# A change to a kernel

A Trainium2 kernel in raw Bass. Each change is traced through the code before it is run; then its result is given, and at the end why.

## The inputs

The reference program's inputs, by name, type and shape:

~~~text
x: float32 [1250, 768]
src: int32 [20000]
dst: int32 [20000]
edge_type_3: int32 [20000]
L0_gnn_W_fc: float32 [64, 64]
L0_gnn_attn_l: float32 [12, 64]
L0_gnn_attn_r: float32 [12, 64]
L0_gnn_W_res: float32 [64, 64]
L0_ffn_router_w: float32 [8, 768]
L0_ffn_w1: float32 [8, 768, 384]
L0_ffn_b1: float32 [8, 384]
L0_ffn_w2: float32 [8, 384, 768]
L0_ffn_b2: float32 [8, 768]
L1_gnn_W1: float32 [3, 768, 768]
L1_gnn_q1: float32 [768, 4]
L1_gnn_k1: float32 [768, 4]
L1_gnn_b1: float32 [768]
L1_gnn_W2: float32 [3, 768, 768]
L1_gnn_q2: float32 [768, 1]
L1_gnn_k2: float32 [768, 1]
L1_gnn_b2: float32 [768]
L1_ffn_g1: float32 [768]
L1_ffn_b1: float32 [768]
L1_ffn_g2: float32 [768]
L1_ffn_b2: float32 [768]
L1_ffn_Wr: float32 [768]
L1_ffn_br: float32 []
L1_ffn_Wq: float32 [768, 768]
L1_ffn_bq: float32 [768]
L1_ffn_Wk: float32 [768, 768]
L1_ffn_bk: float32 [768]
L1_ffn_Wv: float32 [768, 768]
L1_ffn_bv: float32 [768]
L1_ffn_Wo: float32 [768, 768]
L1_ffn_bo: float32 [768]
L1_ffn_Wm: float32 [768, 768]
L1_ffn_bm: float32 [768]
L1_ffn_W1: float32 [768, 384]
L1_ffn_bf1: float32 [384]
L1_ffn_W2: float32 [384, 768]
L1_ffn_bf2: float32 [768]
~~~

## The kernel

This version passes the check below. Parts that the changes do not touch are left out, as marked.

~~~python
from contextlib import ExitStack
import numpy as np
import concourse.bass as bass
from concourse import mybir
F32 = mybir.dt.float32
BF16 = mybir.dt.bfloat16
U16 = mybir.dt.uint16
I32 = mybir.dt.int32
FR = mybir.dt.float32r
ALU = mybir.AluOpType
ACT = mybir.ActivationFunctionType
AX_X = mybir.AxisListType.X
N = 1250
D = 768
E = 20000
R = 3
TP = 125
NT = N // TP
# ... lines 19 to 26 left out
FAR = -1.0e30
# ... lines 28 to 37 left out
    def sb(self, name, shape, dt=F32):
        return self.ctx.enter_context(self.nc.sbuf_tensor(name, shape, dt))
    def ps(self, name, shape):
        return self.ctx.enter_context(self.nc.psum_tensor(name, shape, F32))
    def sem(self, name):
        handle = self.nc.alloc_semaphore(name, self.g.semaphore_ids[self.g.semaphores_used])
        self.g.semaphores_used += 1
        self.g.semaphores_live += 1
        self.ctx.callback(self.give_back, handle)
        return handle
# ... lines 48 to 69 left out
        block = s.block()
        @block.gpsimd
        def _(pool):
            pool.memset(g.ident[:, :], 0.0).then_inc(ident_zero, 1)
            pool.wait_ge(ident_zero, 1)
            pool.affine_select(out=g.ident[:, :], in_=g.ident[:, :], compare_op=ALU.not_equal, fill=1.0,
                               base=0, pattern=[[-1, 128]], channel_multiplier=1).then_inc(ident_done, 1)
            pool.wait_ge(ident_done, 1)
# ... lines 78 to 80 left out
        sb, sem = s.sb, s.sem
# ... lines 82 to 127 left out
        block = s.block()
# ... lines 129 to 177 left out
        def _(pool):
            pool.iota(number[:, :], [[1, KEYS]], base=0, channel_multiplier=0).then_inc(numbers, 1)
            pool.iota(tile_no[:, :], [[1, ET]], base=-ET, channel_multiplier=0,
                      allow_small_or_imprecise_dtypes=True).then_inc(numbers, 1)
            pool.iota(first_key[:, :], [[0, 1]], base=0, channel_multiplier=TP,
                      allow_small_or_imprecise_dtypes=True).then_inc(numbers, 1)
            pool.iota(end_key[:, :], [[0, 1]], base=TP, channel_multiplier=TP,
                      allow_small_or_imprecise_dtypes=True).then_inc(numbers, 1)
            pool.memset(srcT[:, ET:ET + 1], -1.0).then_inc(numbers, 1)
            pool.memset(keyT[:, ET:ET + 1], -1.0).then_inc(numbers, 1)
            pool.memset(zeros[:, :], 0.0).then_inc(numbers, 1)
            pool.memset(ranges[:, 2 * KT:2 * KT + 2], 1).then_inc(numbers, 1)
# ... lines 190 to 304 left out
def normalize(g, tag, src, dst, dstT, gamma=None, beta=None, eps=1e-5, keep_in=None):
    with ExitStack() as ctx:
# ... lines 307 to 318 left out
        block = s.block()
        @block.sync
        def _(sp):
            if gamma is not None:
                for i, v in enumerate((gamma, beta)):
                    sp.dma_start(affine[:, i, :], rows_of(v, P, 0, D)).then_inc(affine_in, 16)
            if keep_in is not None:
                for a, b in SPLIT:
                    sp.dma_start(keep_in[a:b, :, :], src[a:b, :, :]).then_inc(kept, 16)
                sp.wait_ge(kept, 32)
# ... lines 329 to 358 left out
        def _(act):
            act.wait_ge(inv_done, 1)
            act.activation(std_inv[:, :], inv[:, :], ACT.Sqrt).then_inc(root_done, 1)
            if dstT is not None:
                for t in range(NT):
                    act.wait_ge(turned, t + 1)
                    for j in range(2):
                        act.activation(dstT[:, 3 * j:3 * j + 3, t * TP:(t + 1) * TP],
                                       banks[t % 2][j][:, 0:3 * TP].rearrange("p (c t) -> p c t", t=TP),
                                       ACT.Copy).then_inc(copied, 1)
                act.wait_ge(copied, 2 * NT)
        if dstT is not None:
            @block.tensor
            def _(pe):
                for t in range(NT):
                    pe.wait_ge(rows_done, t + 1)
                    if t >= 2:
                        pe.wait_ge(copied, 2 * (t - 1))
                    turn_tile(pe, g, banks[t % 2], dst, t, turned)
def merge_edges(g):
    with ExitStack() as ctx:
# ... lines 380 to 382 left out
        masks_in, merged, summed = s.sems("masks_in", 4), s.sem("masks_merged"), s.sem("counts_summed")
        v_chain, saved = s.sem("merge_vc"), s.sem("counts_saved")
        block = s.block()
        @block.scalar
        def _(act):
            for t in range(NT):
                act.wait_ge(summed, t + 1)
                for a, b in SPLIT:
                    act.dma_start(g.counts_dram[a:b, t, :], g.counts[a:b, t, :]).then_inc(saved, 16)
            act.wait_ge(saved, 32 * NT)
        @block.sync
        def _(sp):
            for t in range(NT):
                if t >= 4:
                    sp.wait_ge(merged, t - 3)
                sp.dma_start(masks_all[t % 4][:, :, :], g.far_dram[t * TP * R:(t * TP + P) * R, :]
                             .rearrange("(d r) s -> d r s", r=R)).then_inc(masks_in[t % 4], 16)
        @block.vector
        def _(dve):
            link = chain(dve, v_chain)
            for t in range(NT):
                dve.wait_ge(masks_in[t % 4], t // 4 * 16 + 16)
                link(dve.tensor_tensor(g.far_u[:, t, :], masks[t % 4][:, 0, :], masks[t % 4][:, 1, :], op=ALU.max))
                dve.tensor_tensor(g.far_u[:, t, :], g.far_u[:, t, :], masks[t % 4][:, 2, :],
                                  op=ALU.max).then_inc(merged, 1)
                by_rel = g.counts[:, t, :].rearrange("p (d r) -> p r d", r=R)
                link(dve.tensor_tensor(g.counts_u[:, t, :], by_rel[:, 0, :], by_rel[:, 1, :], op=ALU.add))
                dve.tensor_tensor(g.counts_u[:, t, :], g.counts_u[:, t, :], by_rel[:, 2, :],
                                  op=ALU.add).then_inc(summed, 1)
            dve.wait_ge(merged, NT)
            dve.wait_ge(summed, NT)
def project_gat(g, hT, w_fc, w_res, attn_l, attn_r, ft, res, ks, qd):
    H, DH = 12, 64
    with ExitStack() as ctx:
# ... lines 417 to 431 left out
        block = s.block()
        @block.sync
        def _(sp):
            for i, w in enumerate((w_fc, w_res)):
                for k in range(2):
                    sp.dma_start(w2[:, i, k * DH:(k + 1) * DH], w).then_inc(w_in, 16)
            for i, a in enumerate((attn_l, attn_r)):
                sp.dma_start(attn[i * H:(i + 1) * H, :], a).then_inc(w_in, 16)
        @block.gpsimd
        def _(pool):
            pool.memset(pair[:, :, :], 0.0).then_inc(zeroed, 1)
            pool.memset(score_w[:, :, :, :], 0.0).then_inc(zeroed, 1)
            pool.memset(ft[:, :, :, DH:DH + 1], 1.0).then_inc(zeroed, 1)
        @block.vector
        def _(dve):
# ... lines 447 to 460 left out
            for t in range(NT):
                dve.wait_ge(made, t + 1)
                dve.tensor_copy(ks[:, t, :], score_ps[t % 2][0:TP, 0:H])
# ... lines 464 to 486 left out
        def _(act):
            for t in range(NT):
                act.wait_ge(made, t + 1)
                act.activation(res[:, t, :].rearrange("p (c e) -> p c e", c=KC), chunks[t % 2][:, :, 1, :], ACT.Copy)
                act.activation(ft[:, t, :, 0:DH].rearrange("p (c k) e -> p c k e", k=2),
                               chunks[t % 2][:, :, 0, :].rearrange("p c (k e) -> p c k e", k=2),
# ... lines 493 to 499 stand in the diff
    RB = len(row)
    MB = 4
    with ExitStack() as ctx:
        s = Scope(g, ctx)
        least_all = s.sb(f"{tag}_least", [P, CH])
# ... lines 505 to 510 left out
        junk = junk or [s.sb(f"{tag}_junk{i}", [TP, N])[:, :] for i in range(2)]
# ... lines 512 to 514 left out
        tile, weights = score_of or (None, None)
# ... lines 516 to 521 left out
        junked, v_chain, low_scaled = s.sem(f"{tag}_junked"), s.sem(f"{tag}_vc"), s.sem(f"{tag}_low_scaled")
        other = beside(s) if beside else None
        block = s.block()
        @block.tensor
        def _(pe):
            if score_of:
                if in_parts:
                    pe.wait_ge(weights_split, 2)
                for t in range(NT):
                    out = score_ps[:, t * 2 * CH:(t + 1) * 2 * CH]
                    for c in range(KC):
                        if in_parts:
                            last = three(pe, out, tile(c, t), [x[:, c, :] for x in weight_parts], c == 0, c == KC - 1)
                        else:
                            last = pe.matmul(out, tile(c, t)[0], weights[:, c, :, :, :].rearrange("p i r h -> p (i r h)"),
# ... lines 537 to 539 left out
            for t in range(NT):
                last = pe.transpose(turn_ps[:, t // 4, (t % 4) * TP:(t % 4 + 1) * TP], ks[:, t, :],
# ... lines 542 to 547 left out
            def _(pool):
                other.pool(pool)
        @block.scalar
        def _(act):
            if other:
                other.load(act)
            act.wait_ge(turned, 1)
            act.activation(rowsT[:, 0:8 * TP].rearrange("p (a b) -> p a b", a=2), turn_ps[:, 0:2, 0:4 * TP],
# ... lines 556 to 564 stand in the diff
                if m >= MB:
                    sp.wait_ge(junked, (m - MB + 1) * group)
                sp.dma_start(mask[m % MB][:, :], mask_of(m // NT, m % NT)).then_inc(mask_in[m % MB], 16)
            def load_rows(n):
                if n >= RB:
                    sp.wait_ge(junked, (n - RB + 1) * NT * group)
# ... lines 571 to 593 left out
        def _(dve):
            link = chain(dve, v_chain)
            if in_parts:
                flat = weights[:, :, :, :, :].rearrange("p c i r h -> p c (i r h)")
# ... lines 598 to 601 left out
            if score_of:
# ... lines 603 to 605 left out
                dve.tensor_copy(ks[:, :, :], parts[:, :, 1, :]).then_inc(scores_out, 1)
            dve.wait_ge(copied, 2)
            dve.tensor_reduce(out=low[:, :], in_=rowsT[:, :], op=ALU.min, axis=AX_X).then_inc(low_done, 1)
            for n in range(NG):
                dve.wait_ge(row_in[n % RB], n // RB * 16 + 16)
                for t in range(NT):
# ... lines 612 to 614 left out
                    for k in range(group):
# ... lines 616 to 620 left out
                        dve.tensor_tensor_reduce(out=junk[i % 2], in0=far, in1=row[n % RB][0:TP, k, :],
                                                 scale=1.0, scalar=3 * FAR, op0=ALU.add, op1=ALU.max,
# ... lines 623 to 628 left out
            link(dve.scalar_tensor_tensor(out=leaky[:, :, :], in0=most[:, :, :], scalar=0.2, in1=most[:, :, :],
                                          op0=ALU.mult, op1=ALU.max))
# ... lines 631 to 634 left out
            for r in range(rels):
                at = slice(r * heads, (r + 1) * heads)
                link(dve.tensor_tensor(shifted[:, :, 0, at], qd[:, :, at], top[:, :, :], op=ALU.subtract))
                link(dve.scalar_tensor_tensor(out=shifted[:, :, 1, at], in0=qd[:, :, at], scalar=0.2,
                                              in1=top[:, :, :], op0=ALU.mult, op1=ALU.subtract))
class RelationWeights:
    def __init__(self, s, g, layers, weights):
        self.g, self.layers, self.weights = g, layers, weights
# ... lines 643 to 650 left out
        self.steps = [(n, r, c) for n in range(len(layers)) for r in range(R) for c in range(KC)]
# ... lines 652 to 664 left out
    def tensor(self, pe):
        pe.wait_ge(self.qk_in, 32 * len(self.layers))
# ... lines 667 to 687 left out
    def scalar(self, act):
        for i in range(len(self.steps)):
# ... lines 690 to 696 left out
            if (i + 1) % (R * KC) == 0:
                n = i // (R * KC)
                H = self.weights[n].shape[4]
# ... lines 700 to 709 left out
        self.g, self.hT, self.w, self.b, self.bias = g, hT, w, b, bias
# ... lines 711 to 762 left out
class WideRelationValues:
    HALF = D // 2
    def __init__(self, s, g, tag, parts, w, b, bias, stage):
        self.g, self.parts, self.w, self.b, self.bias, self.stage = g, parts, w, b, bias, stage
# ... lines 767 to 770 left out
        self.raw_in, self.high, self.low = s.sems(f"{tag}_raw_in", 2), s.sem(f"{tag}_high"), s.sem(f"{tag}_low")
# ... lines 772 to 808 left out
    def scalar(self, act):
# ... lines 810 to 820 left out
        steps = len(self.halves) * NT
# ... lines 822 to 841 left out
def attend(g, tag, heads, width, span, ks, ks_low, shifted, finish):
    CH = ks.shape[2]
# ... lines 844 to 847 left out
    W = span * TP
    steps = [(u, r, t) for u in range(len(units)) for t in range(NT) for r in range(rels)]
    per_unit = NT * rels
    with ExitStack() as ctx:
        s = Scope(g, ctx)
        rows_all = [s.sb(f"{tag}_rows{i}", [P, rels, 2, W]) for i in range(2)]
        rows = [x[0:TP, :, :, :] for x in rows_all]
        shiftedT = rows[1][0:2 * CH, :, :, :].rearrange("p r i w -> p (r i w)")[:, 0:N]
        high = [s.sb(f"{tag}_high{i}", [TP, W]) for i in range(5)]
        lowb = [s.sb(f"{tag}_lowb{i}", [TP, W]) for i in range(4)]
        HB, LB = len(high), len(lowb)
        wts = high
# ... lines 860 to 864 left out
        rows_in = s.sems(f"{tag}_rows_in", 2)
        exp_done, max_done, wts_done, wts_used = (s.sem(f"{tag}_{n}") for n in ("exp", "max", "wts", "wts_used"))
# ... lines 867 to 872 left out
        block = s.block()
# ... lines 874 to 879 left out
        def _(pe):
# ... lines 881 to 885 left out
            for i, (u, r, t) in enumerate(steps):
# ... lines 887 to 894 left out
                pe.wait_ge(wts_done, i + 1)
# ... lines 896 to 900 left out
        def _(act):
            act.wait_ge(turned, 1)
            act.activation(shiftedT[:, 0:8 * TP].rearrange("p (a b) -> p a b", a=2), turn_ps2[:, 0:2, 0:4 * TP],
                           ACT.Copy).then_inc(copied, 1)
            act.activation(shiftedT[:, 8 * TP:N], turn_ps2[:, 2, 0:2 * TP], ACT.Copy).then_inc(copied, 1)
            for i, (u, r, t) in enumerate(steps):
# ... lines 907 to 909 left out
                if i % per_unit == 0:
                    act.wait_ge(rows_in[u % 2], u // 2 * 16 * rels + 16 * rels)
                if i >= HB:
                    act.wait_ge(wts_used, i - HB + 1)
                if i >= LB:
                    act.wait_ge(max_done, i - LB + 1)
                act.activation(high[i % HB][:, 0:w], rows[u % 2][:, r, 0, 0:w], ACT.Exp, bias=ks[:, t, c:c + 1])
                act.activation(lowb[i % LB][:, 0:w], rows[u % 2][:, r, 1, 0:w], ACT.Exp,
                               bias=ks_low[:, t, c:c + 1]).then_inc(exp_done, 1)
# ... lines 919 to 931 left out
        def _(dve):
            link = chain(dve, v_chain)
            def larger(i):
                u, r, t = steps[i]
                w = min(span, NT - units[u][1]) * TP
                dve.wait_ge(exp_done, i + 1)
                dve.tensor_tensor(high[i % HB][:, 0:w], high[i % HB][:, 0:w], lowb[i % LB][:, 0:w],
                                  op=ALU.max).then_inc(max_done, 1)
            larger(0)
            dve.wait_ge(counts_in[0], 32)
            for i, (u, r, t) in enumerate(steps):
# ... lines 943 to 946 left out
                if i + 1 < len(steps):
                    larger(i + 1)
                dve.wait_ge(max_done, i + 1)
                dve.scalar_tensor_tensor(out=wts[i % HB][:, 0:w], in0=high[i % HB][:, 0:w], scalar=1.0,
                                         in1=counts_of(r, t, d0 * TP, w), op0=ALU.min,
                                         op1=ALU.mult).then_inc(wts_done, 1)
# ... lines 953 to 956 left out
        def _(sp):
# ... lines 958 to 962 left out
            def load_rows(u):
                h, d0 = units[u]
                w = min(span, NT - d0) * TP
                for r in range(rels):
                    src = bass.AP(tensor=g.rows_dram.tensor, offset=(r * heads + h) * N + d0 * TP,
                                  ap=[[0, P], [CH * N, 2], [1, w]])
                    sp.dma_start(rows_all[u % 2][:, r, :, 0:w], src).then_inc(rows_in[u % 2], 16)
# ... lines 970 to 973 left out
            for i, (u, r, t) in enumerate(steps):
# ... lines 975 to 978 left out
                             g.values_dram[r, t, :, h * width:(h + 1) * width]
                             ).then_inc(value_in[i % 4], 16)
                if i % per_unit == 4 and u >= 1 and u + 1 < len(units):
                    sp.wait_ge(exp_done, u * per_unit)
                    load_rows(u + 1)
        @block.gpsimd
# ... lines 985 to 992 stand in the diff
    steps = [(h, t) for h in range(H) for t in range(NT)]
    COPY, TURN, TAKE = 3, 5, 7
    HALF = NT // 2
    with ExitStack() as ctx:
        s = Scope(g, ctx)
        rows_all = [s.sb(f"{tag}_rows{i}", [P, 2, N]) for i in range(2)]
        rows = [x[0:TP, :, :] for x in rows_all]
# ... lines 1000 to 1014 stand in the diff
        wts = high
        @block.tensor
        def _(pe):
            for t in range(NT):
                last = pe.transpose(acc[1][0:2 * H, t // 4, (t % 4) * TP:(t % 4 + 1) * TP],
                                    shifted[:, t, :, :].rearrange("p a c -> p (a c)"), g.ident[0:TP, 0:TP])
# ... lines 1021 to 1030 left out
            for i, (h, t) in enumerate(steps):
                if t == 0 and h >= 2:
                    pe.wait_ge(sums_out, h - 1)
                pe.wait_ge(wts_done, i + 1)
                for b, (c0, c1) in enumerate(pieces):
                    last = pe.matmul(acc[h % 2][0:WIDTH, b, 0:c1 - c0], ft[:, t, h, :], wts[i % HB][:, c0:c1],
                                     start=(t == 0), stop=(t == NT - 1))
                last.then_inc(multiplied, 1)
                if t == TURN and h >= 1:
                    turn_sums(h - 1)
            turn_sums(H - 1)
        @block.scalar
        def _(act):
            act.wait_ge(turned, 1)
# ... lines 1045 to 1050 stand in the diff
                    act.wait_ge(sums_turned, h)
# ... lines 1052 to 1076 stand in the diff
                link(dve.tensor_scalar(recip[:, :].rearrange("p (a d) -> p a d", a=2), by_tile[:, :, :, DV], 1e-16, None,
                                       op0=ALU.add))
                link(dve.reciprocal(recip[:, :], recip[:, :]))
                for d in range(NT):
                    at = slice(h * DV, (h + 1) * DV)
                    last = dve.scalar_tensor_tensor(out=res[:, d, at], in0=by_tile[:, d // HALF, d % HALF, 0:DV],
# ... lines 1083 to 1099 stand in the diff
            sp.dma_start(g.rows_dram[0:2 * H, :], shiftedT).then_inc(rows_out, 16)
# ... lines 1101 to 1107 stand in the diff
    CH = ks.shape[2]
    SPAN = 4
    units = [(d, min(d + SPAN, NT)) for d in range(0, NT, SPAN)]
    W = SPAN * TP
    COLS = D + 2
    pieces = [(0, 512), (512, COLS)]
    steps = [(u, r, t) for u in range(len(units)) for t in range(NT) for r in range(CH)]
    per_unit = NT * CH
    with ExitStack() as ctx:
# ... lines 1117 to 1120 left out
        rows = [x[0:TP, :, :, :] for x in rows_all]
        shiftedT = flat[0:2 * CH, 2 * CH * W:2 * CH * W + N]
        high = [s.sb(f"{tag}_high{i}", [TP, W]) for i in range(4)]
        lowb = [s.sb(f"{tag}_lowb{i}", [TP, W]) for i in range(3)]
        HB, LB, PB = len(high), len(lowb), 3
        wts = high
# ... lines 1127 to 1136 left out
        rows_in, counts_in, value_in = s.sems(f"{tag}_rows_in", 2), s.sems(f"{tag}_counts_in", 2), s.sems(f"{tag}_value_in", 3)
        exp_done, max_done, wts_done = s.sem(f"{tag}_exp"), s.sem(f"{tag}_max"), s.sem(f"{tag}_wts_done")
        value_high, wts_high = s.sem(f"{tag}_value_high"), s.sem(f"{tag}_wts_high")
        value_low, wts_low = s.sem(f"{tag}_value_low"), s.sem(f"{tag}_wts_low")
        multiplied, acc_out, v_chain, ends = s.sem(f"{tag}_multiplied"), s.sem(f"{tag}_acc_out"), s.sem(f"{tag}_vc"), s.sem(f"{tag}_ends")
        block = s.block()
# ... lines 1143 to 1147 left out
        def _(pe):
            for t in range(NT):
                last = pe.transpose(turn_ps[:, t // 4, (t % 4) * TP:(t % 4 + 1) * TP],
                                    shifted[:, t, :, :].rearrange("p a c -> p (a c)"), g.ident[0:TP, 0:TP])
            last.then_inc(turned, 1)
            pe.wait_ge(copied, 2)
            for i, (u, r, t) in enumerate(steps):
# ... lines 1155 to 1164 left out
                last.then_inc(multiplied, 1)
        @block.scalar
        def _(act):
            act.wait_ge(turned, 1)
            act.activation(shiftedT[:, 0:8 * TP].rearrange("p (a b) -> p a b", a=2), turn_ps[:, 0:2, 0:4 * TP],
                           ACT.Copy).then_inc(copied, 1)
            act.activation(shiftedT[:, 8 * TP:N], turn_ps[:, 2, 0:2 * TP], ACT.Copy).then_inc(copied, 1)
            act.wait_ge(ends, 3)
            def weigh(i):
                u, r, t = steps[i]
                w = (units[u][1] - units[u][0]) * TP
                if i % per_unit == 0:
                    act.wait_ge(rows_in[u % 2], u // 2 * 16 * CH + 16 * CH)
                if i >= HB:
                    act.wait_ge(wts_low, i - HB + 1)
                if i >= LB:
                    act.wait_ge(max_done, i - LB + 1)
                act.activation(high[i % HB][:, 0:w], rows[u % 2][:, r, 0, 0:w], ACT.Exp, bias=ks[:, t, r:r + 1])
                act.activation(lowb[i % LB][:, 0:w], rows[u % 2][:, r, 1, 0:w], ACT.Exp,
                               bias=ks_low[:, t, r:r + 1]).then_inc(exp_done, 1)
            weigh(0)
            weigh(1)
            for i, (u, r, t) in enumerate(steps):
# ... lines 1188 to 1190 left out
                if i >= PB:
                    act.wait_ge(multiplied, i - PB + 1)
                act.wait_ge(value_in[i % 3], i // 3 * 16 + 16)
                act.activation(value_parts[i % PB][0][:, :], values[i % 3][:, :], ACT.Copy).then_inc(value_high, 1)
                act.wait_ge(wts_done, i + 1)
                act.activation(parts_of(wts_parts[i % PB][0], w), by_tile(wts[i % HB], w), ACT.Copy).then_inc(wts_high, 1)
        @block.vector
        def _(dve):
            link = chain(dve, v_chain)
            def take_out(u):
                d0, d1 = units[u]
                dve.wait_ge(multiplied, (u + 1) * per_unit)
# ... lines 1203 to 1210 left out
            def weigh(i):
                u, r, t = steps[i]
                d0, d1 = units[u]
                w = (d1 - d0) * TP
                dve.wait_ge(exp_done, i + 1)
                dve.tensor_tensor(high[i % HB][:, 0:w], high[i % HB][:, 0:w], lowb[i % LB][:, 0:w],
                                  op=ALU.max).then_inc(max_done, 1)
                dve.wait_ge(max_done, i + 1)
                by_relation = counts[:, t, :].rearrange("p (d r) -> p r d", r=R)[:, r, d0 * TP:d0 * TP + w]
                dve.scalar_tensor_tensor(out=wts[i % HB][:, 0:w], in0=high[i % HB][:, 0:w], scalar=1.0,
                                         in1=by_relation, op0=ALU.min, op1=ALU.mult).then_inc(wts_done, 1)
            dve.wait_ge(counts_in[0], 32)
            weigh(0)
            for i, (u, r, t) in enumerate(steps):
# ... lines 1225 to 1227 left out
                if i + 1 < len(steps):
# ... lines 1229 to 1233 left out
                dve.tensor_tensor(parts_of(wts_parts[i % PB][1], w), by_tile(wts[i % HB], w),
# ... lines 1235 to 1239 left out
        def _(sp):
# ... lines 1241 to 1244 left out
            def load_rows(u):
                d0, d1 = units[u]
                w = (d1 - d0) * TP
                for r in range(CH):
                    src = bass.AP(tensor=g.rows_dram.tensor, offset=r * N + d0 * TP, ap=[[0, P], [CH * N, 2], [1, w]])
                    sp.dma_start(rows_all[u % 2][:, r, :, 0:w], src).then_inc(rows_in[u % 2], 16)
# ... lines 1251 to 1255 left out
            for i, (u, r, t) in enumerate(steps):
# ... lines 1257 to 1260 left out
                if i % per_unit == 4 and u >= 1 and u + 1 < len(units):
                    sp.wait_ge(exp_done, u * per_unit)
                    load_rows(u + 1)
        @block.gpsimd
        def _(pool):
            for v in values:
                pool.memset(v[:, D + 1:D + 2], 0.0)
                pool.memset(v[:, D:D + 1], 1.0).then_inc(ends, 1)
def gat_layer(g, src, dst, etype, w_fc, w_res, attn_l, attn_r, layers, weights):
    nc = g.nc
    H, DH = 12, 64
    with ExitStack() as ctx:
        g.counts = Scope(g, ctx).sb("counts", [TP, NT, KEYS], U16)
        count_edges(g, src, dst, etype)
        merge_edges(g)
    with ExitStack() as ctx:
        s = Scope(g, ctx)
# ... lines 1278 to 1283 stand in the diff
            si = Scope(g, inner)
            ft = si.sb("gat_ft", [TP, NT, H, DH + 1])
            with ExitStack() as inmost:
                hT = Scope(g, inmost).sb("gat_hT", [128, KC, N])
                normalize(g, "gat_ln", g.x, res, hT)
                project_gat(g, hT, w_fc, w_res, attn_l, attn_r, ft, res, ks, qd)
            with ExitStack() as inmost:
# ... lines 1291 to 1298 stand in the diff
        def _(dve):
            for t in range(NT):
                dve.scalar_tensor_tensor(out=g.x[:, t, :], in0=res[:, t, :], scalar=0.0, in1=g.x[:, t, :],
                                         op0=ALU.max, op1=ALU.add).then_inc(added, 1)
            dve.wait_ge(added, NT)
def scratch(g):
# ... lines 1305 to 1320 left out
class ExpertWeights:
    def __init__(self, s, w1, w2):
        X, rows, F = w1.shape
        self.size = rows // 128 * F
# ... lines 1325 to 1328 left out
    def load(self, sp, n, e, loaded):
        sp.dma_start(self.raw[n][:, :].rearrange("p (c f) -> p c f", f=self.sources[n].shape[2]),
                     self.sources[n][e, :, :].rearrange("(c p) f -> p c f", p=128)).then_inc(loaded, 16)
    def split(self, pool, n, e, high_done, high_count, ready):
        at = slice(e % 2 * self.size, (e % 2 + 1) * self.size)
        high, low = (x[:, at] for x in self.parts[n])
        pool.tensor_tensor(high, self.raw[n][:, :], self.zeros[:, :], op=ALU.add).then_inc(high_done, 1)
        pool.wait_ge(high_done, high_count)
        pool.tensor_tensor(low, self.raw[n][:, :], high.bitcast(F32), op=ALU.subtract).then_inc(ready, 1)
def route(g, hT, router_w, gate, gateT, rank, expert_weights):
    X = router_w.shape[0]
    with ExitStack() as ctx:
# ... lines 1341 to 1346 left out
        before = s.sb("route_before", [TP, X, X])
# ... lines 1348 to 1352 left out
        v_chain, before_done, shifted, exp_done = s.sem("route_vc"), s.sem("route_before_done"), s.sem("route_shifted"), s.sem("route_exp")
        gated, gate_turned, gate_out = s.sem("route_gated"), s.sem("route_gate_turned"), s.sem("route_gate_out")
        zeroed, raw_in, high_done, split = (s.sem(f"route_{x}") for x in ("zeroed", "raw_in", "high_done", "split"))
        block = s.block()
        @block.sync
        def _(sp):
            sp.dma_start(rw[:, :], router_w).then_inc(w_in, 16)
            for n in range(2):
                expert_weights.load(sp, n, 0, raw_in)
        @block.gpsimd
        def _(pool):
            pool.memset(before[:, :, :], 1.0).then_inc(before_done, 1)
            pool.wait_ge(before_done, 1)
            pool.affine_select(out=before[:, :, :], in_=before[:, :, :], compare_op=ALU.is_gt, fill=0.0,
                               base=0, pattern=[[1, X], [-1, X]], channel_multiplier=0).then_inc(before_done, 1)
            pool.memset(expert_weights.zeros[:, :], 0.0).then_inc(zeroed, 1)
            pool.wait_ge(zeroed, 1)
            pool.wait_ge(raw_in, 32)
            for n in range(2):
                expert_weights.split(pool, n, 0, high_done, n + 1, split)
            pool.wait_ge(split, 2)
# ... lines 1374 to 1391 left out
        def _(dve):
# ... lines 1393 to 1407 left out
            dve.tensor_tensor(logits[:, :, :], logits[:, :, :], top[:, :].unsqueeze(2).to_broadcast([TP, NT, X]),
                              op=ALU.subtract).then_inc(shifted, 1)
            dve.wait_ge(exp_done, 1)
# ... lines 1411 to 1414 left out
            dve.tensor_tensor(gate[:, :, :], gate[:, :, :], top[:, :].unsqueeze(2).to_broadcast([TP, NT, X]),
                              op=ALU.mult).then_inc(gated, 1)
# ... lines 1417 to 1422 left out
        def _(act):
            act.wait_ge(shifted, 1)
            act.activation(logits[:, :, :], logits[:, :, :], ACT.Exp).then_inc(exp_done, 1)
# ... lines 1426 to 1430 left out
def assign_slots(g, h, rank, gate, x_experts, slots, gates, b2, gateT):
    X = x_experts
    with ExitStack() as ctx:
# ... lines 1434 to 1439 left out
        steps = s.sb("slot_steps", [TP, X, NT])
# ... lines 1441 to 1447 left out
        after = s.sb("slot_after", [1, X - 1, SLOT_TILES])
# ... lines 1449 to 1460 left out
        block = s.block()
# ... lines 1462 to 1555 left out
def experts(g, b1, expert_weights):
    X, F = b1.shape
    FC = F // 128
    with ExitStack() as ctx:
# ... lines 1560 to 1562 left out
        rows = [s.sb(f"moe_rows{u}", [P, D]) for u in range(2)]
# ... lines 1564 to 1574 left out
        rows_in, turned, high_out, low_out = s.sems("moe_rows_in", 2), s.sem("moe_turned"), s.sem("moe_high_out"), s.sem("moe_low_out")
# ... lines 1576 to 1581 left out
        block = s.block()
# ... lines 1583 to 1731 left out
def combine(g, slots, gates):
    with ExitStack() as ctx:
        s = Scope(g, ctx)
        rows = [s.sb(f"comb_rows{i}", [TP, D]) for i in range(6)]
        rows_in, added = [s.software_sem(f"comb_rows_in{i}") for i in range(6)], s.sem("comb_added")
        block = s.block()
        steps = [(c, t) for c in range(2) for t in range(NT)]
        @block.gpsimd
        def _(pool):
            for i, (c, t) in enumerate(steps):
                if i >= 6:
                    pool.wait_ge(added, i - 5)
                pool.indirect_dma_start(out=rows[i % 6][:, :], out_offset=None, in_=g.slot_dram,
                                        in_offset=bass.IndirectOffsetOnAxis(ap=slots[:, t, c:c + 1], axis=0)
                                        ).then_inc(rows_in[i % 6], 16)
        @block.vector
        def _(dve):
            for i, (c, t) in enumerate(steps):
                dve.wait_ge(rows_in[i % 6], i // 6 * 16 + 16)
                if c:
                    dve.wait_ge(added, i - NT + 1)
                dve.scalar_tensor_tensor(out=g.x[:, t, :], in0=rows[i % 6][:, :], scalar=gates[:, t, c:c + 1],
                                         in1=g.x[:, t, :], op0=ALU.mult, op1=ALU.add).then_inc(added, 1)
            dve.wait_ge(added, len(steps))
def moe_layer(g, router_w, w1, b1, w2, b2):
    X = router_w.shape[0]
# ... lines 1758 to 1777 left out
def elu_and_turn(g, h, parts):
    with ExitStack() as ctx:
# ... lines 1780 to 1782 left out
        clipped, exp_done, rows_done, v_chain = s.sem("elu_clipped"), s.sem("elu_exp"), s.sem("elu_rows"), s.sem("elu_vc")
        turned, copied, low_out = s.sem("elu_turned"), s.sem("elu_copied"), s.sem("elu_low_out")
        block = s.block()
# ... lines 1786 to 1817 left out
        def _(act):
            for t in range(NT):
                act.wait_ge(clipped, t + 1)
                act.activation(low[t % 2][:, :], low[t % 2][:, :], ACT.Exp).then_inc(exp_done, 1)
                if t >= 1:
                    take_turned(act, t - 1)
            take_turned(act, NT - 1)
            act.wait_ge(copied, 2 * NT)
        @block.tensor
        def _(pe):
            for t in range(NT):
                pe.wait_ge(rows_done, t + 1)
                if t >= 2:
                    pe.wait_ge(low_out, 2 * (t - 1))
                turn_tile(pe, g, banks[t % 2], h, t, turned)
def rgat_layers(g, w1, b1, w2, b2, weights):
    with ExitStack() as ctx:
# ... lines 1835 to 1837 left out
        for layer, (tag, w) in enumerate((("rg1", w1), ("rg2", w2))):
            H = weights[layer].shape[4]
            with ExitStack() as inner:
                si = Scope(g, inner)
                ks = si.sb(f"{tag}_ks", [TP, NT, R * H])
                qd = si.sb(f"{tag}_qd", [TP, NT, R * H])
                ks_low = si.sb(f"{tag}_ks_low", [TP, NT, R * H])
                shifted = si.sb(f"{tag}_shifted", [TP, NT, 2, R * H])
                bias_all = si.sb(f"{tag}_bias", [P, D])
                bias = bias_all[0:TP, :]
                with ExitStack() as inmost:
# ... lines 1849 to 1858 left out
                    else:
# ... lines 1860 to 1862 left out
                        junk = [free[0:TP, (2 + j) * N:(3 + j) * N] for j in range(2)]
# ... lines 1864 to 1881 left out
DH = D // HEADS
def pick_tokens(g, n, nT, wr, br, wk, bk, wm, keep, picks, picksT, picked_nT, score_rows, kT, w_sb):
    with ExitStack() as ctx:
# ... lines 1885 to 1889 left out
        junk = free[:, 4 * N + D:4 * N + 3 * D].rearrange("p (a d) -> p a d", a=2)
# ... lines 1891 to 1912 left out
        block = s.block()
# ... lines 1914 to 1931 left out
        def _(pool):
            pool.iota(node, [[1, N]], base=0, channel_multiplier=0,
                      allow_small_or_imprecise_dtypes=True).then_inc(ready, 1)
            pool.iota(own[:, :], [[TP, NT]], base=0, channel_multiplier=1,
                      allow_small_or_imprecise_dtypes=True).then_inc(ready, 1)
            pool.memset(ones[:, :], 1.0).then_inc(ready, 1)
            pool.memset(score_rows[:, :], 1.0).then_inc(rows_ready, 1)
        @block.scalar
        def _(act):
            def take_key(i):
# ... lines 1942 to 1944 left out
                act.activation(kT[:, f, a:b], key_ps[i % 2][:, 0:b - a], ACT.Identity,
                               bias=b_cols[:, f:f + 1]).then_inc(key_out, 1)
# ... lines 1947 to 2030 left out
def mix_and_project(g, z, nT, picked_nT, score_rows, keep, bm, wv, wq, bq, v, qT, w_sb):
    with ExitStack() as ctx:
# ... lines 2033 to 2040 left out
        block = s.block()
        jobs = [("mix", t) for t in range(NT)] + [("value", t) for t in range(NT)] + [("query", f) for f in range(KC)]
        weights = {"mix": 0, "value": 1, "query": 2}
        last_of = {kind: max(i for i, j in enumerate(jobs) if j[0] == kind) + 1 for kind in weights}
        @block.sync
        def _(sp):
            sp.dma_start(mixed[1:2, :], rows_of(bm, 1, 0, D)).then_inc(small_in, 16)
            sp.dma_start(b_cols[:, :], columns_of(bq), allow_slow_non_contiguous=True).then_inc(small_in, 16)
            sp.dma_start(w_sb[1], wv.rearrange("(c p) f -> p c f", p=128)).then_inc(w_in[1], 16)
            sp.wait_ge(made, last_of["mix"])
            sp.dma_start(w_sb[0][:, :, :], wq.rearrange("(c p) f -> p c f", p=128)).then_inc(w_in[0], 16)
        @block.tensor
        def _(pe):
# ... lines 2054 to 2060 left out
            for i, (kind, at) in enumerate(jobs):
# ... lines 2062 to 2067 left out
                if kind in ("mix", "value"):
                    rows = slice(at * TP, (at + 1) * TP)
# ... lines 2070 to 2120 left out
        scored, topped, exp_done, scaled, turned, turned_out = (
            s.sem(f"att_{x}") for x in ("scored", "topped", "exp", "scaled", "turned", "turned_out"))
        ctx_made, ctx_out, v_chain, out_made, out_taken, spread, added = (
            s.sem(f"att_{x}") for x in ("ctx_made", "ctx_out", "vc", "out_made", "out_taken", "spread", "added"))
        block = s.block()
        @block.sync
        def _(sp):
            sp.dma_start(bv_cols[:, :], columns_of(bv), allow_slow_non_contiguous=True).then_inc(small_in, 16)
            sp.dma_start(bo_row[:, :], rows_of(bo, 1, 0, D)).then_inc(small_in, 16)
            sp.dma_start(wo_sb[:, :, :], wo.rearrange("(c p) f -> p c f", p=128)).then_inc(wo_in, 16)
        @block.gpsimd
        def _(pool):
            pool.memset(ones[:, :], 1.0).then_inc(one_set, 1)
# ... lines 2134 to 2241 left out
def feed_forward(g, z, nT, w1, b1, w2, b2):
    F = w1.shape[1]
# ... lines 2244 to 2257 left out
        block = s.block()
        ups = [(f, k) for f in range(FC) for k in range(len(TOKENS))]
        @block.sync
        def _(sp):
            for a, b in SPLIT:
                sp.dma_start(g.x_all[a:b, :, :], g.x_dram[a:b, :, :]).then_inc(x_in, 16)
            sp.dma_start(up_w[:, :, :], w1.rearrange("(c p) f -> p c f", p=128)).then_inc(w_in, 16)
            sp.dma_start(down_w[:, :, :], w2.rearrange("(c p) f -> p c f", p=128)).then_inc(w_in, 16)
            sp.dma_start(b1_cols[:, :], columns_of(b1), allow_slow_non_contiguous=True).then_inc(w_in, 16)
            sp.dma_start(b2_row[:, :], rows_of(b2, 1, 0, D)).then_inc(w_in, 16)
        @block.gpsimd
        def _(pool):
            pool.memset(ones[:, :], 1.0).then_inc(one_set, 1)
            pool.wait_ge(x_in, 32)
            for t in range(NT):
                pool.tensor_tensor(g.x[:, t, :], g.x[:, t, :], z[:, t, :], op=ALU.add).then_inc(plus, 1)
# ... lines 2274 to 2297 left out
        def _(act):
            act.wait_ge(w_in, 64)
            for n, (f, k) in enumerate(ups):
                a, b = TOKENS[k]
                act.wait_ge(up_done, n + 1)
                act.activation(inner[:, f, a:b], up_ps[n % 4][:, 0:b - a], ACT.Gelu,
                               bias=b1_cols[:, f:f + 1]).then_inc(gelu_done, 1)
        @block.vector
        def _(dve):
            for t in range(NT):
                dve.wait_ge(down_done, t + 1)
                dve.wait_ge(plus, t + 1)
                x_t = g.x[:, t, :].rearrange("p (a b) -> p a b", a=2)
                dve.tensor_tensor(x_t, x_t, down_ps[t % 2][:, :, 0:384], op=ALU.add).then_inc(added, 1)
            dve.wait_ge(added, NT)
# ... lines 2313 to 2347 left out
        block = s.block()
        last = (NT - 1) * TP
        @block.sync
        def _(sp):
            sp.dma_start(g.x_all[:, 0:NT - 1, :], bass.AP(tensor=x.tensor, offset=0, ap=[[D, P], [TP * D, NT - 1], [1, D]])
                         ).then_inc(x_in, 16)
            for a, b in SPLIT:
                sp.dma_start(g.x_all[a:b, NT - 1, :], x[last + a:last + b, :]).then_inc(x_in, 16)
            sp.wait_ge(x_in, 48)
# ... lines 2357 to 2360 left out
        block = s.block()
        @block.sync
        def _(sp):
            for a, b in SPLIT:
                sp.dma_start(out.rearrange("(t p) d -> p t d", p=TP)[a:b, :, :], g.x_all[a:b, :, :]).then_inc(x_out, 16)
            sp.wait_ge(x_out, 32)
# ... lines 2367 to 2387 left out
            g.counts_u = sf.sb("counts_u", [TP, NT, N], U16)
            g.far_u = sf.sb("far_u", [TP, NT, N], BF16)
# ... lines 2390 to 2410 left out
~~~

## The check

Each version is built for the chip and then run in the instruction-level simulator with its race detector on. The run must end, and the outputs must be finite and agree with the reference within bounds. A version can fail by a data race, a semaphore race, a deadlock, NaN or inf, wrong values, a read of memory that it has not written, or a refusal by the build. The simulator fills memory that was never written with NaN and refuses most reads of bytes that still belong to an earlier tile. The race detector takes semaphore waits and drains, with what follows from them, as order. Queue order serves between TensorE's matmuls and transposes, except in the row-tile case below; on another engine it does not order a compute instruction's write after an earlier compute instruction's read, whatever the distance. It also counts as data races, when nothing orders them, two engines on one PSUM bank and 32-partition quadrant, reads included; two matmuls from different row tiles of one tiling mode into one bank and quadrant; and two Pool instructions in which different Q7 cores both read or both write the same 16 partitions, the cores being counted from each operand's start partition. A wait on an engine's compute instruction covers its earlier compute instructions. Most reads of SBUF or PSUM bytes last written under another tensor's name are refused, padding included.

## Change 1, to the kernel above

~~~diff
--- before.py
+++ after.py
@@ -493,7 +493,7 @@
                                ACT.Copy).then_inc(values_out, 1)
             act.wait_ge(values_out, NT)
 def greatest(g, tag, heads, group, row, mask_of, ks, qd, ks_low, shifted, score_of=None, beside=None,
-             junk=None):
+             junk=None, ks_gap=None):
     CH = ks.shape[2]
     rels = CH // heads
     NG = CH // group
@@ -556,9 +556,11 @@
                            ACT.Copy).then_inc(copied, 1)
             act.activation(rowsT[:, 8 * TP:N], turn_ps[:, 2, 0:2 * TP], ACT.Copy).then_inc(copied, 1)
             act.activation(ks_low[:, :, :], ks[:, :, :], ACT.Copy, scale=0.2).then_inc(low_scaled, 1)
+            if ks_gap is not None:
+                act.activation(ks_gap[:, :, :], ks[:, :, :], ACT.Copy, scale=0.8).then_inc(low_scaled, 1)
             if other:
                 other.scalar(act)
-            act.wait_ge(low_scaled, 1)
+            act.wait_ge(low_scaled, 1 if ks_gap is None else 2)
         @block.sync
         def _(sp):
             def load_masks(m):
@@ -985,8 +987,8 @@
         def _(pool):
             for i in range(4):
                 pool.memset(stream[i][:, width:width + 1], 1.0).then_inc(ones, 1)
-def attend_narrow(g, tag, ks, ks_low, shifted, ft, res):
-    H = ks.shape[2]
+def attend_narrow(g, tag, ks_gap, ks_low, shifted, ft, res):
+    H = ks_gap.shape[2]
     WIDTH = ft.shape[3]
     DV = WIDTH - 1
     pieces = [(0, 512), (512, 1024), (1024, N)]
@@ -1000,15 +1002,20 @@
         shiftedT = rows[1][0:2 * H, 0, :]
         masks = g.far_u[:, :, :].rearrange("p t n -> p (t n)").bitcast(F32)
         high = [masks[:, i * N:(i + 1) * N] for i in range(NT // 2)]
-        lowb = [s.sb(f"{tag}_lowb{i}", [TP, N])[:, :] for i in range(4)]
-        HB, LB = len(high), len(lowb)
+        HB, LEAD = len(high), 2
+        merged = g.counts_u[:, :, :].rearrange("p t n -> p (t n)").bitcast(F32)
+        logs = ([s.sb(f"{tag}_log{i}", [TP, N])[:, :] for i in range(NT // 2)]
+                + [merged[:, i * N:(i + 1) * N] for i in range(NT // 2)])
         sumsT = s.sb(f"{tag}_sumsT", [WIDTH, N])
         recip = s.sb(f"{tag}_recip", [TP, NT])
         acc = [s.ps(f"{tag}_acc{i}", [128, 3, 512]) for i in range(2)]
         back = s.ps(f"{tag}_back", [TP, 2, 512])
         turned, copied, rows_out = s.sem(f"{tag}_turned"), s.sem(f"{tag}_copied"), s.sem(f"{tag}_rows_out")
         rows_in = s.sems(f"{tag}_rows_in", 2)
-        exp_done, max_done, wts_done = s.sem(f"{tag}_exp"), s.sem(f"{tag}_max"), s.sem(f"{tag}_wts_done")
+        lifted, wts_done = s.sem(f"{tag}_lifted"), s.sem(f"{tag}_wts_done")
+        counts_up, log_taken = s.sem(f"{tag}_counts_up"), s.sem(f"{tag}_log_taken")
+        even_logs, odd_logs = s.sem(f"{tag}_even_logs"), s.sem(f"{tag}_odd_logs")
+        even_added, odd_added = s.sem(f"{tag}_even_added"), s.sem(f"{tag}_odd_added")
         multiplied, sums_out, sums_turned = s.sem(f"{tag}_multiplied"), s.sem(f"{tag}_sums_out"), s.sem(f"{tag}_sums_turned")
         taken, v_chain = s.sem(f"{tag}_taken"), s.sem(f"{tag}_vc")
         block = s.block()
@@ -1045,6 +1052,9 @@
             act.activation(shiftedT[:, 0:8 * TP].rearrange("p (a b) -> p a b", a=2), acc[1][0:2 * H, 0:2, 0:4 * TP],
                            ACT.Copy).then_inc(copied, 1)
             act.activation(shiftedT[:, 8 * TP:N], acc[1][0:2 * H, 2, 0:2 * TP], ACT.Copy).then_inc(copied, 1)
+            for t in range(NT):
+                act.wait_ge(counts_up, t + 1)
+                act.activation(high[2 * t % 4], high[2 * t % 4], ACT.Ln).then_inc(log_taken, 1)
             def copy_sums(h):
                 act.wait_ge(multiplied, (h + 1) * NT)
                 if h >= 1:
@@ -1052,25 +1062,39 @@
                 act.activation(sumsT[:, :], acc[h % 2][0:WIDTH, :, :].rearrange("p a b -> p (a b)")[:, 0:N],
                                ACT.Copy).then_inc(sums_out, 1)
             for i, (h, t) in enumerate(steps):
-                if t == 0:
-                    act.wait_ge(rows_in[h % 2], h // 2 * 16 + 16)
-                if i >= HB:
-                    act.wait_ge(multiplied, i - HB + 1)
-                if i >= LB:
-                    act.wait_ge(max_done, i - LB + 1)
-                act.activation(high[i % HB], rows[h % 2][:, 0, :], ACT.Exp, bias=ks[:, t, h:h + 1])
-                act.activation(lowb[i % LB], rows[h % 2][:, 1, :], ACT.Exp,
-                               bias=ks_low[:, t, h:h + 1]).then_inc(exp_done, 1)
+                if i % 2 == 0:
+                    act.wait_ge(even_added, i // 2 + 1)
+                else:
+                    act.wait_ge(odd_added, i // 2 + 1)
+                act.activation(wts[i % HB], high[i % HB], ACT.Exp, bias=ks_low[:, t, h:h + 1]).then_inc(wts_done, 1)
                 if t == COPY and h >= 1:
                     copy_sums(h - 1)
             copy_sums(H - 1)
         @block.vector
         def _(dve):
             link = chain(dve, v_chain)
-            def larger(i):
-                dve.wait_ge(exp_done, i + 1)
-                dve.tensor_tensor(high[i % HB], high[i % HB], lowb[i % LB],
-                                  op=ALU.max).then_inc(max_done, 1)
+            def lift(i):
+                h, t = steps[i]
+                if t == 0:
+                    dve.wait_ge(rows_in[h % 2], h // 2 * 16 + 16)
+                if i >= HB:
+                    dve.wait_ge(multiplied, i - HB + 1)
+                dve.scalar_tensor_tensor(out=high[i % HB], in0=rows[h % 2][:, 0, :], scalar=ks_gap[:, t, h:h + 1],
+                                         in1=rows[h % 2][:, 1, :], op0=ALU.add, op1=ALU.max).then_inc(lifted, 1)
+            def add_even_log(t):
+                dve.wait_ge(log_taken, t + 1)
+                dve.tensor_tensor(logs[t], high[2 * t % 4], high[(2 * t + 1) % 4], op=ALU.add).then_inc(even_logs, 1)
+            for t in range(NT):
+                if t >= 2 and t % 2 == 0:
+                    dve.wait_ge(even_logs, t // 2)
+                elif t >= 2:
+                    dve.wait_ge(odd_logs, t // 2)
+                dve.tensor_scalar(high[(2 * t + 1) % 4], g.counts_u[:, t, :], 0.5, FAR, op0=ALU.is_lt, op1=ALU.mult)
+                dve.tensor_scalar(high[2 * t % 4], g.counts_u[:, t, :], 1.0, None, op0=ALU.max).then_inc(counts_up, 1)
+                if t % 2 == 1:
+                    add_even_log(t - 1)
+            dve.wait_ge(even_logs, NT // 2)
+            dve.wait_ge(odd_logs, NT // 2)
             def take_out(h):
                 dve.wait_ge(sums_turned, h + 1)
                 by_tile = back[:, :, 0:HALF * WIDTH].rearrange("p a (d w) -> p a d w", w=WIDTH)
@@ -1083,17 +1107,27 @@
                                                     scalar=recip[:, d:d + 1], in1=res[:, d, at],
                                                     op0=ALU.mult, op1=ALU.add)
                 last.then_inc(taken, 1)
-            larger(0)
+            for i in range(LEAD):
+                lift(i)
             for i, (h, t) in enumerate(steps):
-                if i + 1 < len(steps):
-                    larger(i + 1)
-                dve.wait_ge(max_done, i + 1)
-                dve.scalar_tensor_tensor(out=wts[i % HB], in0=high[i % HB], scalar=1.0,
-                                         in1=g.counts_u[:, t, :], op0=ALU.min, op1=ALU.mult).then_inc(wts_done, 1)
+                if i + LEAD < len(steps):
+                    lift(i + LEAD)
+                if i % 2 == 0:
+                    dve.wait_ge(lifted, i + 1)
+                    dve.tensor_tensor(high[i % HB], high[i % HB], logs[t], op=ALU.add).then_inc(even_added, 1)
                 if t == TAKE and h >= 1:
                     take_out(h - 1)
             take_out(H - 1)
             dve.wait_ge(taken, H)
+        @block.gpsimd
+        def _(pool):
+            for t in range(1, NT, 2):
+                pool.wait_ge(log_taken, t + 1)
+                pool.tensor_tensor(logs[t], high[2 * t % 4], high[(2 * t + 1) % 4], op=ALU.add).then_inc(odd_logs, 1)
+            pool.wait_ge(odd_logs, NT // 2)
+            for i in range(1, len(steps), 2):
+                pool.wait_ge(lifted, i + 1)
+                pool.tensor_tensor(high[i % HB], high[i % HB], logs[steps[i][1]], op=ALU.add).then_inc(odd_added, 1)
         @block.sync
         def _(sp):
             sp.wait_ge(copied, 2)
@@ -1101,7 +1135,7 @@
             sp.wait_ge(rows_out, 16)
             for h in range(H):
                 if h >= 2:
-                    sp.wait_ge(exp_done, (h - 1) * NT)
+                    sp.wait_ge(lifted, (h - 1) * NT)
                 src = bass.AP(tensor=g.rows_dram.tensor, offset=h * N, ap=[[0, P], [H * N, 2], [1, N]])
                 sp.dma_start(rows_all[h % 2][:, :, :], src).then_inc(rows_in[h % 2], 16)
 def attend_wide(g, tag, ks, ks_low, shifted, room, finish):
@@ -1278,6 +1312,7 @@
         ks = s.sb("gat_ks", [TP, NT, H])
         qd = s.sb("gat_qd", [TP, NT, H])
         ks_low = s.sb("gat_ks_low", [TP, NT, H])
+        ks_gap = s.sb("gat_ks_gap", [TP, NT, H])
         shifted = s.sb("gat_shifted", [TP, NT, 2, H])
         res = s.sb("gat_res", [TP, NT, D])
         with ExitStack() as inner:
@@ -1291,8 +1326,8 @@
                 sm = Scope(g, inmost)
                 row = [sm.sb(f"gat_row{i}", [P, 1, N])[:, :, :] for i in range(3)]
                 greatest(g, "gat", H, 1, row, None, ks, qd, ks_low, shifted,
-                         beside=lambda sc: RelationWeights(sc, g, layers, weights))
-            attend_narrow(g, "gat2", ks, ks_low, shifted, ft, res)
+                         beside=lambda sc: RelationWeights(sc, g, layers, weights), ks_gap=ks_gap)
+            attend_narrow(g, "gat2", ks_gap, ks_low, shifted, ft, res)
         added = s.sem("gat_added")
         block = s.block()
         @block.vector
~~~

### Trace

1. The hunks in diff order.
 - `greatest`: new argument `ks_gap`, one more ACT copy with scale 0.8 that increments `low_scaled`, and a final wait of 2.
 - `attend_narrow` signature: `ks` becomes `ks_gap`.
 - Buffers: four `lowb` go. Ten `logs` come, five new SBUF tiles and five views of `g.counts_u`. `HB` stays 5; `LEAD` is 2.
 - Semaphores: `exp_done` and `max_done` go. `lifted`, `counts_up`, `log_taken`, `even_logs`, `odd_logs`, `even_added` and `odd_added` come.
 - ACT: ten `Ln` in place, then one `Exp` in place per step, which now increments `wts_done`.
 - DVE: a log preamble, `lift`, and the even adds.
 - Pool: a new body with odd logs and odd adds.
 - SP: row reload waits on `lifted`.
 - `gat_layer`: allocates `ks_gap` and passes it.

2. Algebra. The old weight was count * min(1, max(exp(ks+row0), exp(0.2ks+row1))). The new one is exp(0.2ks + max(0.8ks+row0, row1) + log). For a count c of at least 1, log = Ln(c) + 0. For c = 0 it is Ln(1) + FAR = -1e30, so Exp gives 0. The lost `min` guarded unmasked values; FAR now enters before the Exp. Could a destination without edges cancel FAR? Even if its `most` stayed near -1e30, `leaky` would take max(0.2x, x), about -2e29, and a shifted row near +2e29 would leave -8e29, still 0. Lines 631-634, which form `top`, are left out.

3. Views. `counts_u` is [TP, 10, 1250] U16, 25000 bytes per partition, or 6250 fp32, exactly five rows of 1250. `logs[5+j]` covers count tiles 2j and 2j+1. Is a count tile overwritten before it is read? `logs[5]` (tiles 0, 1) is written by Pool after `log_taken` >= 6. ACT's sixth Ln waited on `counts_up` 6, so DVE has finished reading tiles 0 to 5. `logs[6]` (tiles 2, 3) waits on 7, `logs[7]` (4, 5) on 8, `logs[8]` (6, 7) on 9, `logs[9]` (8, 9) on 10. In each case both tiles were read first. The name is still `counts_u`, and the printed later stages take counts from `counts_dram`.

4. Preamble slots. Even t uses slots 0 and 1; odd t uses 2 and 3.
 - t=0: DVE writes high[1], then high[0] with `counts_up` 1. ACT does Ln on high[0].
 - t=1: DVE writes 3 and 2, then `add_even_log(0)` waits `log_taken` 1 and raises `even_logs` to 1.
 - t=2 waits `even_logs` 1 before rewriting 0 and 1. t=3 waits `odd_logs` 1, Pool's t=1 add, before rewriting 2 and 3.
 - t=8 waits `even_logs` 4; t=9 waits `odd_logs` 4; `add_even_log(8)` then gives 5.
 
 The first write of a pair has no increment of its own, but the second's `counts_up` covers it. No cycle arises: Pool's t=1 add needs `log_taken` 2, which needs DVE's t=1 only.

5. From preamble to main loop. `dve.wait_ge(even_logs, NT // 2)` and the same for `odd_logs` precede `lift(0)`. Slots 0 to 3 are therefore free of Pool, ACT and DVE accesses. Slot 4 is untouched here; its earlier reader is `greatest`, in an earlier block, and the old kernel likewise overwrote `far_u` across that boundary, from another engine. The same two waits make `logs` readable: even ones are DVE's own, and Pool waits `odd_logs` 5 before its adds.

6. Main loop, first trips. `lift(0)` waits `rows_in[0]` 16, writes high[0], `lifted` 1; `lift(1)` writes high[1]. At i=0, `lift(2)`, then wait `lifted` 1, add `logs[0]`, `even_added` 1. ACT i=0 waits `even_added` 1, Exp, `wts_done` 1. Pool i=1 waits `lifted` 2, adds `logs[1]`, `odd_added` 1; ACT i=1 waits `odd_added` 0+1. NT is even, so parity of i equals parity of t.

7. Slot reuse: does `lift(5)` overwrite high[0] early? It waits `multiplied` 1. That matmul waited `wts_done` 1 from ACT's Exp, which waited `even_added` 1. For slot 1, `lift(6)` waits `multiplied` 2, whose chain passes through Pool's add. The whole chain is semaphores. Mid trip i=57: `lift(59)` waits `multiplied` 55. Last step i=119, t=9: odd, `odd_added` 60, and Pool makes exactly 60 odd adds.

8. Deadlock. At DVE step i, `lift(i+2)` needs matmuls through i-3, whose adds precede it. `take_out(h-1)` at 10h+7 needs `turn_sums(h-1)`, issued after matmul 10h+5, whose even adds come earlier and whose odd add needs only `lifted` 10h+6, already given. `copy_sums(h-1)` sits at ACT step 10h+3 and needs `multiplied` 10h. PE at head h, t=0 needs `sums_out` h-1, made at ACT step 10(h-1)+3. All point backwards.

9. Rows. Only `lift` reads them now. Reload of head h>=2 waits `lifted` (h-1)*10, meaning heads 0 to h-2 are read. Load h's wait precedes load h+2 on the same semaphore, so the 16s do not mix. `rows[1]` holding `shiftedT` is reloaded after `rows_out` 16.

10. Semaphores each have one incrementing engine: `lifted`, `counts_up` and the even ones DVE; the odd ones Pool; `log_taken` and `wts_done` ACT. PE's first use of acc[1] for head 1 waits `wts_done` 11, an ACT instruction after the copies from acc[1], so the PSUM banks are ordered too.

11. Legality. The Trainium skill's PSUM page bars GpSimd from PSUM; Pool's operands are all SBUF fp32, starting at partition 0, so the cores keep their own partitions. The pointer scalar `ks_gap[:, t, h:h+1]` is [TP, 1] fp32. `tensor_scalar` reads U16 and writes fp32, with small exact counts. `ks_gap` is fully written in `greatest`, and ACT waits `low_scaled` 2 there.

12. Space grows by one 5000-byte tile and 480 bytes. Named tensors in `attend_narrow`: x 30720, the two merged arrays 50000, res 30720, ft 31200, the four score arrays 1920, shifted 960, rows 20000, logs 25000, sumsT and recip 5040, ident 512: 196072 bytes, against about 212992. Small tensors declared in left-out lines remain, and nothing printed fills the 16 KB gap.

13. Weighing. The riskiest new access is the write of `logs[5..9]` over `counts_u`; `log_taken` t+1, which follows `counts_up` t+1, closes it. The slot handover DVE to Pool to ACT is closed by `lifted`, `odd_added` and `multiplied`. Remaining doubt lies in left-out lines. The forecast is a pass.

Verdict before the run: it passes the check (chance of passing: 83 in 100).

### Result

The version passed the check. It also gave the right result on a Trainium2 chip.

## Why change 1 passed

A near version failed with a data race:

~~~text
RaceCondition: Single-core race (core 0)
WRITE(far_u) without proper synchronization with prior op READ(far_u) which is DVE instruction #843, but this WRITE is only synchronized with DVE instructions through #842.
Prior Instruction I-3488 : DVE TensorTensor wait:S[gat2_log_taken]>=9 out=[dt.float32@counts_u_set+3750:[[6250, 125], [1, 1250]]] in=[dt.float32@far_u_set:[[6250, 125], [1, 1250]], dt.float32@far_u_set+1250:[[6250, 125], [1, 1250]]] op=AluOpType.add  update:S[gat2_even_logs]++1
[cut]
~~~

From that version to this one:

~~~diff
--- before.py
+++ after.py
@@ -1094,4 +1094,5 @@
                 if t % 2 == 1:
                     add_even_log(t - 1)
+            dve.wait_ge(even_logs, NT // 2)
             dve.wait_ge(odd_logs, NT // 2)
             def take_out(h):
~~~

The easiest place to break is the handover from the log preamble to the main loop. `add_even_log(8)` reads high[0] and high[1] in `far_u`, and soon after it `lift(0)` and `lift(1)` write those slots, all on DVE. `dve.wait_ge(even_logs, NT // 2)` waits for the fifth even add and so orders the writes after that read.

The near version differs only by lacking this line. Its message names the fp32 add into `counts_u_set+3750`, which is `logs[8]`, reading `far_u_set` at 0 and +1250 and waiting for `gat2_log_taken` 9: this is `add_even_log(8)`. The write is not named; it is likely `lift(0)`.

The remaining `odd_logs` wait reached only #842. Pool's t=9 add waits for `log_taken` 10, and that Ln waited for `counts_up` 10, the DVE instruction issued just before `add_even_log(8)`. Hence #843 stayed uncovered.

The deciding rule is the check's, shown at work by the message: queue order on DVE does not order a write after an earlier read. The Trainium skill's VectorE page measures stale same-engine read-after-write, not this direction, and what the near version does on a chip is not shown here.

In the main loop `lift(i)` waits for `multiplied` i-4, whose chain runs through `wts_done` and the even or odd add.

The trace in hindsight. The forecast was right. Step 5 decided it: it quoted `even_logs` beside `odd_logs` before `lift(0)` and concluded that slots 0 to 3 are free, which is the protection the near version lacked. Step 7 closed the later reuse of slots. Step 13 ranked the overwrite of `counts_u` as riskiest, while the near version broke at step 5's place.

Step 2 on destinations without edges and step 12 on small tensors rested on left-out lines. The pass settles space, and settles the values for the tested inputs only.

To carry over. When a setup phase on DVE reads slots that its main loop then rewrites, check that a wait covers the last setup read itself; a wait on another engine's last instruction may reach only the DVE instruction before it.
